# A change to a kernel

A Trainium2 kernel in raw Bass. Each change is traced through the code before it is run; then its result is given, and at the end why.

## The inputs

From the reference program:

~~~python
kernel_name = 'mk_perceiver_d1_seqx_r4_82c844'
~~~

The reference program's inputs, by name, type and shape:

~~~text
x: float32 [1, 256, 512]
ctx_2048: float32 [1, 4096, 512]
L0_xattn_Wq: float32 [512, 512]
L0_xattn_bq: float32 [512]
L0_xattn_Wkv: float32 [512, 1024]
L0_xattn_bkv: float32 [1024]
L0_xattn_Wp: float32 [512, 512]
L0_xattn_bp: float32 [512]
L0_attn_W_D_Q: float32 [512, 384]
L0_attn_W_U_Q: float32 [384, 2048]
L0_attn_W_Q_R: float32 [384, 1024]
L0_attn_W_D_KV: float32 [512, 128]
L0_attn_W_U_K: float32 [128, 2048]
L0_attn_W_K_R: float32 [512, 1024]
L0_attn_W_U_V: float32 [128, 2048]
L0_attn_W_O: float32 [2048, 512]
L0_ffn_w_gate: float32 [2048, 512]
L0_ffn_w_up: float32 [2048, 512]
L0_ffn_w_down: float32 [512, 2048]
~~~

## The kernel

This version passes the check below. Parts that the changes do not touch are left out, as marked.

~~~python
from contextlib import ExitStack
import math
import numpy as np
import concourse.bass as bass
from concourse import mybir
F32 = mybir.dt.float32
BF16 = mybir.dt.bfloat16
I32 = mybir.dt.int32
ALU = mybir.AluOpType
ACT = mybir.ActivationFunctionType
AX = mybir.AxisListType.X
P = 128
D = 512
N = 256
QT = N // P
M = 4096
KC = D // P
H, HD = 16, 32
G = 4
HG = H // G
# ... lines 21 to 26 left out
MAGIC = 12582912.0
EPS = 1e-5
LN255 = math.log(255.0)
BY_DVE = (0,)
NH, DH, DR = 16, 128, 64
DCQ, DCV = 384, 128
QC = DCQ // P
I = 2048
IB = I // P
def build(nc, x, ctxT, wkv, bkvT, wq, bq, wp, bp, wdq, wuq, wqr, wdkv, wuk, wkr, wuv, wo,
          wg, wu, wd, ident, identb, rotate, cosT, sinT, had, out):
    with ExitStack() as es:
        sk_dram = nc.dram_tensor("key_scales", [G, P, P], F32).ap()
# ... lines 40 to 42 left out
        def at(off, shape, dt=F32):
            n = int(np.prod(shape)) * (2 if dt == BF16 else 4)
            ap = arena[:, off // 4:(off + n) // 4]
            if dt != F32:
                ap = ap.bitcast(dt)
            if len(shape) == 2:
                ap = ap.rearrange("p (a b) -> p a b", a=shape[0])
            elif len(shape) == 3:
                ap = ap.rearrange("p (a b c) -> p a b c", a=shape[0], b=shape[1])
            return ap
# ... lines 53 to 57 left out
        o_ctx = place(4 * KC * M)
        o_v32 = place(4 * M)
        o_skb = place(3 * 4 * M // 2)
        o_sc = place(2 * 4 * M)
        o_p = place(2 * M)
# ... lines 63 to 117 left out
        ps = es.enter_context(nc.psum_tensor("ps", [P, 8, 512], F32))
        def sem(name):
            return es.enter_context(nc.semaphore(name))
        ld_ctx = [sem(f"ld_ctx{j}") for j in range(STEPS)]
        ld_wkv = [sem("ld_wk"), sem("ld_wv")]
        ld_x, ld_wq, ld_const, ld_bq = sem("ld_x"), sem("ld_wq"), sem("ld_const"), sem("ld_bq")
        ld_skb = [sem(f"ld_skb{b}") for b in range(3)]
        st_sk = sem("st_sk")
        chain = sem("dve_chain")
        achain = sem("act_chain")
        s_std, s_xn, s_xnT, s_xnTe, s_q, s_qb, s_qT, s_qTe = (sem(n) for n in (
            "std_done", "xn_done", "xnT_psum", "xnT_sbuf", "q_psum", "qb_done", "qT_psum", "qT_sbuf"))
        s_var = sem("var_done")
        kmax, kscale, kinvs = sem("k_max"), sem("k_scale"), sem("k_inverse")
        kproj, kevac, kx, kxu, kbr, kbt, kbe = (sem(n) for n in (
            "k_projected", "k_evacuated", "k_turned", "k_scaled", "k_rounded", "k_back", "k_stored"))
        vscale, vunit, kunit = sem("v_scales"), sem("v_units"), sem("k_units")
        vproj, vevac, vabs, vint, vtr, vst = (sem(n) for n in (
            "v_projected", "v_evacuated", "v_absmax", "v_rounded", "v_turned", "v_stored"))
        skt, sktE = sem("sk_turned"), sem("sk_evacuated")
        scs, scu, mf, eb, ex, pr = (sem(n) for n in (
            "scores_psum", "scores_scaled", "max_done", "exp_bias", "exp_done", "p_rounded"))
        rt, ri = sem("sum_done"), sem("sum_inverse")
        tp, tdve, tact, pv, pvu = (sem(n) for n in (
            "p_turned", "pT_by_dve", "pT_by_act", "pv_psum", "pv_used"))
        off = o_ctx
        mla = {}
        for name, shape in (("dq", [KC, DCQ]), ("dkv", [KC, DCV]), ("kr", [KC, NH * DR]), ("qr", [QC, NH * DR]),
                            ("uk", [NH * DH]), ("uq", [QC, NH * DH]), ("uv", [NH * DH])):
            mla[name] = at(off, shape)
            off += 4 * int(np.prod(shape))
        assert off <= o_skb
# ... lines 150 to 157 stand in the diff
        oTx = at(o_skb + 14336, [G, N])
        xn2 = at(o_skb + 18432, [QT, D])
        xnT2 = at(o_skb + 22528, [KC, N])
        qccT = at(o_skb + 26624, [4, N])
        cos_sb = at(o_skb + 30720, [N])
        sin_sb = at(o_skb + 31744, [N])
        wo_sb = at(o_skb, [NH, D])
        tt = [at(o_skb, [QT, I]), at(o_skb + 16384, [QT, I])]
        rest = o_skb + 32768
        e2 = at(rest, [2, QT, N])
        pT2 = at(rest + 4096, [2, QT, N])
        rtmp = at(rest + 8192, [2, N])
        rot_sb = at(rest + 10240, [P])
        ones = at(rest + 10752, [P])
# ... lines 172 to 182 stand in the diff
        qrT = at(o_p + 49152, [NH // 2, N])
        krT = at(o_p + 57344, [NH // 2, N])
        assert o_p + 65536 <= o_oall
# ... lines 186 to 194 stand in the diff
        wsum = small([12])
        wmean = small([3])
        winv = small([3])
# ... lines 198 to 203 stand in the diff
        oxt, oxe, wpp, oxp, x1s = (sem(n) for n in ("ox_turned", "ox_stored", "wp_scaled", "ox_projected", "x1_done"))
        pj, pja, pjd, rp, rpu = (sem(n) for n in ("job_done", "job_by_act", "job_by_dve", "rotated", "rope_done"))
        sc2, nb2, ex2, pn2, pt2, pe2, av2, as2, wo2 = (sem(n) for n in (
            "scores2", "bias2", "exp2", "p2_scaled", "p2_turned", "p2_stored", "av2", "av2_stored", "wo2_done"))
# ... lines 208 to 217 stand in the diff
        def jobs():
            x_of = lambda k: xnT2[:, k, :]
            q_of = lambda k: qccT[:, k, :]
            c_of = lambda k: qccT[:, QC, :]
            col = lambda name: (lambda k, m: mla[name][:, k, m * P:(m + 1) * P])
            out = [(qccT[:, 0:2, :], [(lambda k, m=m: mla["dq"][:, k, m * P:(m + 1) * P], x_of, KC) for m in (0, 1)]),
                   (qccT[:, 2:4, :], [(lambda k: mla["dq"][:, k, 2 * P:3 * P], x_of, KC),
                                      (lambda k: mla["dkv"][:, k, :], x_of, KC)])]
            out += pairs(krT, col("kr"), x_of, KC, NH // 2)
            out += pairs(qrT, col("qr"), q_of, QC, NH // 2)
            out += pairs(kbT, lambda k, m: mla["uk"][:, m * P:(m + 1) * P], c_of, 1, NH)
            out += pairs(qbT, col("uq"), q_of, QC, NH)
# ... lines 230 to 235 left out
        JOBS = jobs()
        NJ = len(JOBS)
        KR0, QR0, UK0, UQ0, V0 = 2, 6, 10, 18, 26
        NROPE = NH // 2
        need_w = {0: ["dq"], 1: ["dkv"], KR0: ["kr"], QR0: ["qr"], UK0: ["uk"], UQ0: ["uq"], V0: ["uv"]}
# ... lines 241 to 246 left out
        def skb_half(h, half):
            return 2 * h + half
        @block.sync
        def _(sp):
            sp.dma_start(x_sb, x.rearrange("(t p) d -> p t d", p=P)).then_inc(ld_x, 16)
            sp.dma_start(id32[:, :], ident).then_inc(ld_const, 16)
            sp.dma_start(idb[:, :], identb).then_inc(ld_const, 16)
            sp.dma_start(bkv_sb[:, :], bkvT).then_inc(ld_const, 16)
            sp.dma_start(bq_sb, bq.partition_broadcast(P)).then_inc(ld_bq, 16)
            sp.dma_start(wkv_sb[:, 0], wkv[:, 0, 0]).then_inc(ld_wkv[0], 16)
            for j in range(STEPS):
                if j == 1:
                    sp.dma_start(wq_sb, wq).then_inc(ld_wq, 16)
                sp.dma_start(ctx_sb[:, :, j * TOK:(j + 1) * TOK],
                             ctxT.rearrange("(k p) t -> p k t", p=P)[:, :, j * TOK:(j + 1) * TOK]
                             ).then_inc(ld_ctx[j], 16)
            sp.dma_start(wkv_sb[:, 1], wkv[:, 0, 1]).then_inc(ld_wkv[1], 16)
            for g in range(G):
                if g + 1 < G:
                    sp.wait_ge(kproj, STEPS * (g + 1))
                    sp.dma_start(wkv_sb[:, 0], wkv[:, g + 1, 0]).then_inc(ld_wkv[0], 16)
                sp.wait_ge(sktE, g + 1)
                sp.dma_start(sk_dram[g], skT[:, :]).then_inc(st_sk, 16)
                sp.wait_ge(st_sk, 16 * (g + 1))
                for hh in range(HG):
                    for half in range(2):
                        n = skb_half(HG * g + hh, half)
                        if n >= 3:
                            h3, f3 = (n - 3) // 2, (n - 3) % 2
                            sp.wait_ge(scu, NCH * (2 * h3 + 1) + 2 * f3 + 2)
                        src = sk_dram[g].rearrange("(h t) p -> h (t p)", h=HG)[
                            hh:hh + 1, half * (M // 2):(half + 1) * (M // 2)]
                        sp.dma_start(skb[:, n % 3], src.partition_broadcast(P)).then_inc(ld_skb[n % 3], 16)
                    if hh == 0 and g + 1 < G:
                        sp.wait_ge(vproj, STEPS * (g + 1))
                        sp.dma_start(wkv_sb[:, 1], wkv[:, g + 1, 1]).then_inc(ld_wkv[1], 16)
            sp.wait_ge(vproj, STEPS * G)
# ... lines 284 to 296 stand in the diff
            sp.wait_ge(st_out, 16 * QT)
        def proj_bank(n):
            return 4 if n < 2 * STEPS and n % 2 else 7
        def turn_bank(n):
            return 3 if n < STEPS and n % 2 else 5
# ... lines 302 to 304 left out
        def _(pe):
# ... lines 306 to 310 left out
            def turn_latents():
                for t in range(QT):
                    pe.wait_ge(s_xn, t + 1)
                    for k in range(KC):
                        last = pe.transpose(ps[:, t, k * P:(k + 1) * P], xn[:, t, k * P:(k + 1) * P], id32[:, :])
                    last.then_inc(s_xnT, 1)
            def project_queries():
                pe.wait_ge(ld_wq, 16)
                pe.wait_ge(s_xnTe, QT)
                for t in range(QT):
                    for k in range(KC):
                        last = pe.matmul(ps[:, t, :], xnT[:, k, t * P:(t + 1) * P], wq_sb[:, k, :],
                                         start=(k == 0), stop=(k == KC - 1))
# ... lines 324 to 486 left out
                                     start=(g == 0), stop=(g == G - 1))
                last.then_inc(oxp, 1)
            for t in range(QT):
                pe.wait_ge(s_xn, QT + t + 1)
                for k in range(KC):
# ... lines 492 to 519 stand in the diff
                if h >= 2:
                    pe.wait_ge(ex2, h - 1)
                a = DR * (h % 2)
                for t in range(QT):
                    o = ps[:, h % 2, t * N:(t + 1) * N]
                    q = slice(t * P, (t + 1) * P)
                    pe.matmul(o, qbT[:, h, q], kbT[:, h, :], start=True, stop=False)
                    last = pe.matmul(o, qrT[a:a + DR, h // 2, q], krT[a:a + DR, h // 2, :], start=False, stop=True)
                last.then_inc(sc2, 1)
            def turn2(h):
# ... lines 530 to 532 left out
                for kt in range(QT):
                    for t in range(QT):
                        last = pe.transpose(ps[:, 2 + h % 2, kt * N + t * P:kt * N + (t + 1) * P],
                                            e2[:, h % 2, t, kt * P:(kt + 1) * P], id32[:, :])
                last.then_inc(pt2, 1)
            def values2(h):
                pe.wait_ge(pe2, h + 1)
                if h >= 2:
                    pe.wait_ge(as2, h - 1)
# ... lines 542 to 560 stand in the diff
                if 0 <= i - 1 < NH:
                    turn2(i - 1)
                if 0 <= i - 2 < NH:
                    values2(i - 2)
                if 0 <= i - 3 < NH:
                    project2(i - 3)
            pe.wait_ge(ld_const, 64)
            for t in range(QT):
                pe.wait_ge(xis, t + 1)
                for k in range(KC):
# ... lines 571 to 585 stand in the diff
                pe.wait_ge(ue, n + 1)
                if n >= 2:
                    pe.wait_ge(ye, n - 1)
                for b in range(4):
                    last = pe.matmul(ps[:, 6 + n % 2, b * P:(b + 1) * P], uT[:, n % 2, b, :], had_sb,
                                     start=True, stop=True)
                last.then_inc(hp, 1)
            def down(t):
                pe.wait_ge(tie, 2 * t + 2)
                if t == 0:
                    pe.wait_ge(wdr, 4)
                for b in range(IB):
                    last = pe.matmul(ps[:, 2 + t, :], tiT[:, b, t * P:(t + 1) * P],
# ... lines 599 to 606 stand in the diff
                        last = pe.transpose(ps[:, half, :].bitcast(BF16)[:, b * P:(b + 1) * P],
# ... lines 608 to 614 stand in the diff
                    for b in range(4):
                        a = ((n % 4) * 4 + b) * P
                        last = pe.transpose(ps[:, 4 + n % 2, b * P:(b + 1) * P], tt[0][:, t, a:a + P], id32[:, :])
                    last.then_inc(ut, 1)
# ... lines 619 to 629 stand in the diff
        @block.vector
        def _(dve):
            linked = [0]
            def link(ins):
                linked[0] += 1
                ins.then_inc(chain, 1)
                dve.wait_ge(chain, linked[0])
            def round_to(dst, src, mark):
                dve.tensor_scalar(dst, src, MAGIC, -MAGIC, ALU.add, ALU.add).then_inc(mark, 1)
            def layernorm(src, dst, n):
                for t in range(QT):
                    link(dve.bn_stats(stats[:, t, :], src[:, t, :]))
                    link(dve.bn_aggr(mv[:, t, :], stats[:, t, :]))
                dve.tensor_scalar(rstd[:, :], mv[:, :, 1], EPS, None, ALU.add).then_inc(s_var, 1)
                dve.wait_ge(s_std, n + 1)
                link(dve.reciprocal(rstd[:, :], rstd[:, :]))
                for t in range(QT):
                    dve.tensor_scalar(dst[:, t, :], src[:, t, :], mv[:, t, 0:1], rstd[:, t:t + 1],
                                      ALU.subtract, ALU.mult).then_inc(s_xn, 1)
            def round_queries():
                dve.wait_ge(ld_bq, 16)
                for t in range(QT):
                    hs = slice(t * H, (t + 1) * H)
                    dve.wait_ge(s_q, t + 1)
                    link(dve.tensor_tensor(q32[:, t, :], ps[:, t, :], bq_sb, ALU.add))
                    link(dve.tensor_scalar(q32[:, t, :], q32[:, t, :], HD ** -0.5, None, ALU.mult))
                    heads = q32[:, t, :].rearrange("p (h d) -> p h d", h=H)
                    link(dve.tensor_reduce(qmax[:, hs], heads, AX, ALU.max, apply_absolute_value=True))
                    link(dve.tensor_scalar(sq[:, hs], qmax[:, hs], 1.0 / 127.0, 1e-8, ALU.mult, ALU.max))
                    link(dve.reciprocal(qinv[:, hs], sq[:, hs]))
                    link(dve.tensor_scalar(nsq[:, hs], sq[:, hs], -1.0, None, ALU.mult))
                    link(dve.tensor_tensor(heads, heads, qinv[:, hs].unsqueeze(2).broadcast_to([P, H, HD]),
                                           ALU.mult))
# ... lines 663 to 667 left out
            def key_max(g, j):
# ... lines 669 to 674 left out
                dve.tensor_reduce(scale_place(j), turned_keys(n), AX, ALU.max,
                                  apply_absolute_value=True).then_inc(kmax, 1)
# ... lines 677 to 682 left out
            def key_inverse(g, j):
# ... lines 684 to 686 left out
                dve.reciprocal(kinv[:, :].rearrange("p (t h) -> p t h", t=4), scale_place(j)).then_inc(kinvs, 1)
            def key_units(g, j):
# ... lines 689 to 692 left out
                dve.tensor_tensor(k32[:, n % 2, :].rearrange("p (a d) -> p a d", d=HD), turned_keys(n),
                                  kinv[:, :].unsqueeze(2).broadcast_to([P, H, HD]), ALU.mult).then_inc(kxu, 1)
            def max_values(g, j):
# ... lines 696 to 698 left out
                link(dve.tensor_reduce(vmax[:, j:j + 1], v32[:, j * TOK:(j + 1) * TOK], AX, ALU.max,
                                       apply_absolute_value=True))
                if j == STEPS - 1:
                    link(dve.tensor_reduce(sv[:, g:g + 1], vmax[:, :], AX, ALU.max))
                    link(dve.tensor_scalar(sv[:, g:g + 1], sv[:, g:g + 1], 1.0 / 127.0, 1e-8, ALU.mult, ALU.max))
                    dve.reciprocal(vinv[:, g:g + 1], sv[:, g:g + 1]).then_inc(vscale, 1)
            def scale_scores(u, c):
                h, n = u // QT, u * NCH + c
                half = skb_half(h, c // 2)
                dve.wait_ge(ld_skb[half % 3], 16 * (half // 3 + 1))
# ... lines 709 to 719 left out
            def score_max(u):
                dve.wait_ge(scu, (u + 1) * NCH)
                dve.tensor_reduce(mfin[:, u % 2:u % 2 + 1], smax[:, u % 2, :], AX, ALU.max).then_inc(mf, 1)
            def exp_bias(u):
# ... lines 724 to 727 left out
                dve.tensor_scalar(ebias[:, u % 2:u % 2 + 1], mfin[:, u % 2:u % 2 + 1], nsq[:, i:i + 1], LN255,
                                  ALU.mult, ALU.add).then_inc(eb, 1)
            def exp_sum(u):
                dve.tensor_tensor(rtot[:, u:u + 1], rsum[:, u, 0:1], rsum[:, u, 1:2], ALU.add).then_inc(rt, 1)
            def out_scale(u):
                dve.wait_ge(rt, u + 1)
                dve.reciprocal(rinv[:, u:u + 1], rtot[:, u:u + 1]).then_inc(ri, 1)
# ... lines 735 to 746 left out
            def store_out(u):
# ... lines 748 to 750 left out
                dve.tensor_scalar(o_all[:, t, h * HD:(h + 1) * HD], ps[:, 6, 0:HD], rinv[:, u:u + 1], None,
                                  ALU.mult).then_inc(pvu, 1)
# ... lines 753 to 795 left out
            for g in range(G):
                dve.tensor_scalar(wp_sb[:, g, :], wp_sb[:, g, :], sv[:, g:g + 1], None, ALU.mult).then_inc(wpp, 1)
            for t in range(QT):
                link(dve.tensor_tensor(xr[:, t, :], xr[:, t, :], bp_sb, ALU.add))
            for t in range(QT):
# ... lines 801 to 840 stand in the diff
            for i in range(NH + 3):
                if i < NH:
                    dve.wait_ge(sc2, i + 1)
                    if i >= 2:
                        dve.wait_ge(ex2, i - 1)
                    link(dve.tensor_reduce(nmax2[:, i % 2, :], ps[:, i % 2, :].rearrange("p (t k) -> p t k", t=QT),
                                           AX, ALU.max))
                    dve.tensor_scalar(nmax2[:, i % 2, :], nmax2[:, i % 2, :], -DH ** -0.5, None,
                                      ALU.mult).then_inc(nb2, 1)
                h = i - 1
                if 0 <= h < NH:
                    dve.wait_ge(ex2, h + 1)
                    link(dve.reciprocal(sum2[:, h % 2, :], sum2[:, h % 2, :]))
                    for t in range(QT):
                        ins = dve.tensor_scalar(e2[:, h % 2, t, :], e2[:, h % 2, t, :], sum2[:, h % 2, t:t + 1],
                                                None, ALU.mult)
                    ins.then_inc(pn2, 1)
# ... lines 858 to 917 stand in the diff
                                         ALU.mult, ALU.add).then_inc(fin, 1)
        @block.gpsimd
        def _(pool):
            def round_keys(g, j):
# ... lines 922 to 926 left out
                pool.tensor_scalar(k, k, 1.0, MAGIC, ALU.mult, ALU.add).then_inc(kunit, 1)
# ... lines 928 to 930 left out
                pool.tensor_scalar(kb[:, n % 2, :], k, 1.0, -MAGIC, ALU.mult, ALU.add).then_inc(kbr, 1)
            def round_values(g, c):
# ... lines 933 to 935 left out
                pool.tensor_scalar(v, v, vinv[:, g:g + 1], MAGIC, ALU.mult, ALU.add).then_inc(vunit, 1)
# ... lines 937 to 939 left out
                pool.tensor_scalar(vb[:, c % 2, :], v, 1.0, -MAGIC, ALU.mult, ALU.add).then_inc(vint, 1)
# ... lines 941 to 946 left out
                    round_keys(todo[0][0], todo[0][1] - 1)
                    round_keys(todo[0][0], todo[0][1])
                if 0 <= s < UNITS and s % SLOTS == 0:
                    round_values(s // SLOTS, 3)
# ... lines 951 to 957 stand in the diff
                pool.wait_ge(wdch, n + 2)
# ... lines 959 to 965 stand in the diff
                act.wait_ge(s_var, n + 1)
                act.activation(rstd[:, :], rstd[:, :], ACT.Sqrt).then_inc(s_std, 1)
            def store_latents():
                for t in range(QT):
                    act.wait_ge(s_xnT, t + 1)
                    act.activation(xnT[:, :, t * P:(t + 1) * P], ps[:, t, :].rearrange("p (k a) -> p k a", k=KC),
                                   ACT.Copy).then_inc(s_xnTe, 1)
            def store_queries():
                act.wait_ge(s_qT, 1)
                act.activation(qT.rearrange("p g (t a) -> p g t a", t=QT),
                               ps[:, 2, :].bitcast(BF16).rearrange("p (t g a) -> p g t a", t=QT, g=G),
                               ACT.Copy).then_inc(s_qTe, 1)
            def store_projection(g, t):
# ... lines 979 to 981 left out
                if t < STEPS:
# ... lines 983 to 985 left out
                    act.activation(k32[:, n % 2, :], ps[:, bank, :], ACT.Identity,
                                   bias=bkv_sb[:, g:g + 1]).then_inc(kevac, 1)
                else:
# ... lines 989 to 991 left out
                    act.activation(v32[:, j * TOK:(j + 1) * TOK], ps[:, bank, :], ACT.Identity,
                                   bias=bkv_sb[:, G + g:G + g + 1]).then_inc(vevac, 1)
            def store_keys(g, t):
                if 2 <= t <= STEPS + 1:
# ... lines 996 to 998 left out
                    act.activation(kT[:, g % 2, (t - 2) * TOK:(t - 1) * TOK],
                                   ps[:, 6, :].bitcast(BF16)[:, 0:TOK], ACT.Copy).then_inc(kbe, 1)
                if t == STEPS + 3:
# ... lines 1002 to 1004 left out
                    act.activation(skT[:, :], ps[:, 6, 0:P], ACT.Copy).then_inc(sktE, 1)
            def exponentials(u, half):
                i = (u % QT) * H + u // QT
                act.wait_ge(eb, u + 1)
                part = sc[:, u % 2, half * (M // 2):(half + 1) * (M // 2)]
                act.activation(part, part, ACT.Exp, bias=ebias[:, u % 2:u % 2 + 1],
                               scale=sq[:, i:i + 1], accum_out=rsum[:, u, half:half + 1]).then_inc(ex, 1)
            def store_pT(u, q):
# ... lines 1013 to 1015 left out
                act.activation(pT[:, 8 * q:8 * q + 8, :].rearrange("p a b -> p (a b)"),
                               ps[:, p_bank(u, q), :].bitcast(BF16), ACT.Copy).then_inc(tact, 1)
            def store_values(g, c):
# ... lines 1019 to 1021 left out
                act.activation(vI[:, g % 2, 8 * c:8 * c + 8, :].rearrange("p a b -> p (a b)"),
                               ps[:, 6, :].bitcast(BF16), ACT.Copy).then_inc(vst, 1)
# ... lines 1024 to 1058 left out
            act.dma_start(cos_sb, cosT).then_inc(ld_rope, 16)
            act.dma_start(sin_sb, sinT).then_inc(ld_rope, 16)
            act.wait_ge(pr, UNITS)
            act.dma_start(rot_sb, rotate).then_inc(ld_rope, 16)
            act.dma_start(had_sb, had).then_inc(ld_const, 16)
            for t in range(QT):
                act.wait_ge(oxt, t + 1)
                act.activation(oTx[:, :, t * P:(t + 1) * P], ps[:, t, :].rearrange("p (k a) -> p k a", k=G),
                               ACT.Copy).then_inc(oxe, 1)
            std(1)
            for t in range(QT):
# ... lines 1070 to 1082 stand in the diff
                    if i >= 2:
                        act.wait_ge(pt2, i - 1)
                    for t in range(QT):
                        ins = act.activation(e2[:, i % 2, t, :], ps[:, i % 2, t * N:(t + 1) * N], ACT.Exp,
                                             bias=nmax2[:, i % 2, t:t + 1], scale=DH ** -0.5,
                                             accum_out=sum2[:, i % 2, t:t + 1])
                    ins.then_inc(ex2, 1)
                h = i - 1
                if h >= 0:
                    act.wait_ge(pt2, h + 1)
                    if h >= 2:
# ... lines 1094 to 1099 stand in the diff
                act.activation(xiT[:, :, t * P:(t + 1) * P],
                               ps[:, 4 + t, :].bitcast(BF16)[:, 0:D].rearrange("p (k a) -> p k a", k=KC),
                               ACT.Copy).then_inc(xie, 1)
# ... lines 1103 to 1120 stand in the diff
                               scale=I ** -0.5).then_inc(ye, 1)
            for n in range(8):
                act.wait_ge(ut, n + 1)
                if n >= 2:
                    act.wait_ge(hp, n - 1)
                act.activation(uT[:, n % 2, :, :], ps[:, 4 + n % 2, :].rearrange("p (a b) -> p a b", a=4),
                               ACT.Copy).then_inc(ue, 1)
# ... lines 1128 to 1130 left out
            for t in range(QT):
                for half in range(2):
                    act.wait_ge(tit, 2 * t + half + 1)
                    act.activation(tiT[:, 8 * half:8 * half + 8, t * P:(t + 1) * P],
                                   ps[:, half, :].bitcast(BF16).rearrange("p (a b) -> p a b", a=8),
                                   ACT.Copy).then_inc(tie, 1)
def constants():
    f = np.float32
    inv = (1.0 / f(10000.0) ** (np.arange(0, DR, 2, dtype=f) / f(DR))).astype(f)
    ang = np.arange(N, dtype=f)[:, None] * inv[None, :]
# ... lines 1141 to 1148 left out
    had = np.ones((1, 1), f)
# ... lines 1150 to 1153 left out
def kernel(x, ctx_2048, L0_xattn_Wq, L0_xattn_bq, L0_xattn_Wkv, L0_xattn_bkv, L0_xattn_Wp, L0_xattn_bp,
# ... lines 1155 to 1164 left out
    arrays = dict(
# ... lines 1166 to 1171 left out
        wd=rows(np.asarray(L0_ffn_w_down).T).reshape(P, 4, 2048), ident=c["ident"],
# ... lines 1173 to 1175 left out
    ins, fed = {}, {}
    for name, a in arrays.items():
        a = np.ascontiguousarray(a)
        fed["in_" + name] = a
        ins[name] = nc.dram_tensor("in_" + name, a.shape, mybir.dt.from_np(a.dtype), kind="ExternalInput").ap()
# ... lines 1181 to 1184 left out
~~~

## The check

Each version is built for the chip and then run in the instruction-level simulator with its race detector on. The run must end, and the outputs must be finite and agree with the reference within bounds. A version can fail by a data race, a semaphore race, a deadlock, NaN or inf, wrong values, a read of memory that it has not written, or a refusal by the build. The simulator fills memory that was never written with NaN and refuses most reads of bytes that still belong to an earlier tile. The race detector takes semaphore waits and drains, with what follows from them, as order. Queue order serves between TensorE's matmuls and transposes, except in the row-tile case below; on another engine it does not order a compute instruction's write after an earlier compute instruction's read, whatever the distance. It also counts as data races, when nothing orders them, two engines on one PSUM bank and 32-partition quadrant, reads included; two matmuls from different row tiles of one tiling mode into one bank and quadrant; and two Pool instructions in which different Q7 cores both read or both write the same 16 partitions, the cores being counted from each operand's start partition. A wait on an engine's compute instruction covers its earlier compute instructions. Most reads of SBUF or PSUM bytes last written under another tensor's name are refused, padding included.

## Change 1, to the kernel above

~~~diff
--- before.py
+++ after.py
@@ -150,8 +150,10 @@
         WCH = 2048
         wg32 = at(o_ctx + 8192, [KC, I])
         wu32 = at(o_ctx + 8192 + 32768, [KC, I])
-        wgb = [at(o_ctx + 8192 * k, [I], BF16) for k in range(KC)]
-        wub = [at(o_ctx + 32768 + 8192 * k, [I], BF16) for k in range(KC)]
+        wgb = [at(o_ctx + o, [I], BF16) for o in (0, 4096, 8192, 12288)]
+        wub = [at(o_ctx + o, [I], BF16) for o in (73728, 77824, 40960, 45056)]
+        wdb = [at(o_ctx + 57344 + 4096 * k, [WCH], BF16) for k in range(4)]
+        wd32 = [at(o_ctx + o, [WCH]) for o in (16384, 24576, 32768, 49152)]
         wp_sb = at(o_skb, [G, D])
         bp_sb = at(o_skb + 8192, [D])
         xr = at(o_skb + 10240, [QT, D])
@@ -172,11 +174,12 @@
         had_sb = at(rest + 11264, [P])
         xi = at(rest + 11776, [QT, D], BF16)
         xiT = at(rest + 13824, [KC, N], BF16)
-        sil = at(rest + 15872, [2, D])
+        sil = at(rest + 15872, [4, D])
+        junk = at(rest + 15872, [WCH])
         uT = at(rest + 19968, [2, 4, P])
         tiT = at(rest, [IB, N], BF16)
         xn3 = pT2.rearrange("p a b c -> p (a b c)").rearrange("p (a b) -> p a b", a=QT)
-        assert rest + 24064 <= o_p
+        assert rest + 24064 <= o_p and o_ctx + 73728 + 8192 <= o_skb
         qbT = at(o_p, [NH, N])
         v2 = at(o_p + 16384, [QT, NH * DH])
         kbT = at(o_p + 32768, [NH, N])
@@ -186,9 +189,6 @@
         oT2 = qbT
         y_sb = at(o_p, [QT, I])
         ti = at(o_p + 16384, [QT, I], BF16)
-        wd32 = at(o_p + 32768, [4, WCH])
-        wdb = [at(o_p + 24576 + 8192 * k, [WCH], BF16) for k in range(4)]
-        ti_f32 = at(o_p + 16384, [2 * WCH])
         x1 = o_all
         nmax2 = small([2, QT])
         sum2 = small([2, QT])
@@ -198,6 +198,8 @@
         amax = small([QT])
         ascale = small([QT])
         deq = small([3, QT])
+        MEAN_AT = (0, 6, 12)
+        BF = 84
         ld_a = {n: sem("ld_w_" + n) for n in mla}
         ld_xr, ld_wp, ld_rope = sem("ld_xr"), sem("ld_wp"), sem("ld_rope")
         ld_wo, ld_g, ld_u, ld_d = sem("ld_wo"), sem("ld_gate"), sem("ld_up"), sem("ld_down")
@@ -208,10 +210,27 @@
         ones_s, wgs, wum, gq = sem("ones_set"), sem("w_summed"), sem("w_mean"), sem("gate_up_rounded")
         xis, xit, xie, gp, ga, gd = (sem(n) for n in (
             "xi_done", "xi_turned", "xi_stored", "gate_up_psum", "silu_done", "gated"))
-        wda, wdm, wdsc, wdr, wdch = sem("down_abs"), sem("down_mean_psum"), sem("down_scale"), sem("down_rounded"), sem("pool_chain")
+        wdsc, wdr, wdch, tern = sem("down_scale"), sem("down_rounded"), sem("pool_chain"), sem("ternary_steps")
+        fwp, bfd, bfp = sem("butterflies_by_pool"), sem("butterfly_steps"), sem("butterfly_steps_by_pool")
         fw, ut, ue, hp, ye, tis, tit, tie, dn, fin, st_out = (sem(n) for n in (
             "butterflies", "u_turned", "u_stored", "had_psum", "y_stored", "ti_done", "ti_turned", "ti_stored",
             "down_psum", "x3_done", "st_out"))
+        def rope_after(n):
+            r = n - (UQ0 - 1)
+            return r if 0 <= r < NROPE else None
+        def rope_raw(r):
+            return JOBS[KR0 + r][0]
+        def butterflies(eng, t, cols, mark, done):
+            for stage in range(4):
+                src, dst = tt[stage % 2], tt[(stage + 1) % 2]
+                a, b = (m[:, t, :].rearrange("p (n two m w) -> p n two m w", two=2, m=1 << stage, w=P)
+                        for m in (src, dst))
+                eng.tensor_tensor(b[:, :, 0, :, cols], a[:, :, 0, :, cols], a[:, :, 1, :, cols],
+                                  ALU.add).then_inc(mark, 1)
+                eng.tensor_tensor(b[:, :, 1, :, cols], a[:, :, 0, :, cols], a[:, :, 1, :, cols],
+                                  ALU.subtract).then_inc(mark, 1)
+                eng.wait_ge(mark, 8 * t + 2 * stage + 2)
+            eng.sem_inc(done, 1)
         def pairs(dst, w, src, kc, blocks):
             return [(dst[:, b:b + 2, :], [(lambda k, m=m: w(k, m), src, kc) for m in (b, b + 1)])
                     for b in range(0, blocks, 2)]
@@ -284,13 +303,15 @@
             sp.wait_ge(vint, NCH * G)
             for name, src in (("dq", wdq), ("dkv", wdkv), ("kr", wkr), ("qr", wqr), ("uk", wuk), ("uq", wuq), ("uv", wuv)):
                 sp.dma_start(mla[name], src).then_inc(ld_a[name], 16)
+            sp.wait_ge(pj, UQ0)
+            sp.dma_start(wg32, wg).then_inc(ld_g, 16)
             sp.wait_ge(pj, NJ)
-            sp.dma_start(wg32, wg).then_inc(ld_g, 16)
             sp.wait_ge(rpu, NROPE)
             sp.dma_start(wo_sb, wo).then_inc(ld_wo, 16)
             sp.dma_start(wu32, wu).then_inc(ld_u, 16)
-            sp.wait_ge(sc2, NH)
-            sp.dma_start(wd32, wd).then_inc(ld_d, 16)
+            for k in range(4):
+                sp.wait_ge(tern, 3 * (KC if k < 3 else KC + 2))
+                sp.dma_start(wd32[k], wd[:, k]).then_inc(ld_d, 16)
             for t in range(QT):
                 sp.wait_ge(fin, t + 1)
                 sp.dma_start(out.rearrange("(t p) d -> t p d", p=P)[t], x1[:, t, :]).then_inc(st_out, 16)
@@ -492,28 +513,32 @@
                     last = pe.transpose(ps[:, 4 + t, k * P:(k + 1) * P], xn2[:, t, k * P:(k + 1) * P], id32[:, :])
                 last.then_inc(s_xnT, 1)
             pe.wait_ge(s_xnTe, 2 * QT)
+            pe.wait_ge(ld_rope, 48)
             for n, (dst, products) in enumerate(JOBS):
                 for name in need_w.get(n, []):
                     pe.wait_ge(ld_a[name], 16)
                 if n == QR0:
                     pe.wait_ge(pja, 1)
                     pe.wait_ge(pjd, 1)
-                if n >= 8:
-                    pe.wait_ge(pjd if n % 2 else pja, (n - 8) // 2 + 1)
+                if n >= 6:
+                    pe.wait_ge(pjd if n % 2 else pja, (n - 6) // 2 + 1)
                 width = 512 // len(products)
                 for b, (lhs, rhs, kc) in enumerate(products):
                     for k in range(kc):
-                        last = pe.matmul(ps[:, n % 8, b * width:(b + 1) * width], lhs(k), rhs(k),
+                        last = pe.matmul(ps[:, n % 6, b * width:(b + 1) * width], lhs(k), rhs(k),
                                          start=(k == 0), stop=(k == kc - 1))
                 last.then_inc(pj, 1)
-            pe.wait_ge(ld_rope, 48)
+                r = rope_after(n)
+                if r is not None:
+                    pe.wait_ge(pjd if r % 2 else pja, (KR0 + r) // 2 + 1)
+                    if r >= 2:
+                        pe.wait_ge(rpu, r - 1)
+                    for b in range(2):
+                        last = pe.matmul(ps[:, 6 + r % 2, b * N:(b + 1) * N], rot_sb, rope_raw(r)[:, b, :],
+                                         start=True, stop=True)
+                    last.then_inc(rp, 1)
             pe.wait_ge(pja, NJ // 2)
             pe.wait_ge(pjd, NJ // 2)
-            for r in range(NROPE):
-                raw = (krT if r < NROPE // 2 else qrT)[:, 2 * (r % (NROPE // 2)):2 * (r % (NROPE // 2)) + 2, :]
-                for b in range(2):
-                    last = pe.matmul(ps[:, r, b * N:(b + 1) * N], rot_sb, raw[:, b, :], start=True, stop=True)
-                last.then_inc(rp, 1)
             def scores2(h):
                 if h == 0:
                     pe.wait_ge(rpu, NROPE)
@@ -542,19 +567,19 @@
                 for kt in range(QT):
                     last = pe.matmul(ps[:, 4 + h % 2, 0:N], v2[:, kt, h * DH:(h + 1) * DH], pT2[:, h % 2, kt, :],
                                      start=(kt == 0), stop=(kt == QT - 1))
-                if h == 8:
-                    pe.wait_ge(wgs, 8)
+                if h in MEAN_AT:
+                    a = MEAN_AT.index(h)
+                    pe.wait_ge(wgs, 4 * (a + 1))
                     pe.wait_ge(ones_s, 1)
-                    last = pe.matmul(ps[:, 4, N:N + 8], ones, wsum[:, 0:8], start=True, stop=True)
+                    last = pe.matmul(ps[:, 4, N:N + 4], ones, wsum[:, 4 * a:4 * a + 4], start=True, stop=True)
                 last.then_inc(av2, 1)
             def project2(h):
                 pe.wait_ge(as2, h + 1)
                 if h == 0:
                     pe.wait_ge(ld_wo, 16)
                 for t in range(QT):
-                    last = pe.matmul(ps[:, 6 + t, :], oT2[:, h, t * P:(t + 1) * P], wo_sb[:, h, :],
-                                     start=(h == 0), stop=(h == NH - 1))
-                last.then_inc(wo2, 1)
+                    pe.matmul(ps[:, 6 + t, :], oT2[:, h, t * P:(t + 1) * P], wo_sb[:, h, :],
+                              start=(h == 0), stop=(h == NH - 1)).then_inc(wo2, 1)
             for i in range(NH + 3):
                 if i < NH:
                     scores2(i)
@@ -571,15 +596,15 @@
                     last = pe.transpose(ps[:, 4 + t, :].bitcast(BF16)[:, k * P:(k + 1) * P],
                                         xi[:, t, k * P:(k + 1) * P], idb[:, :])
                 last.then_inc(xit, 1)
-            pe.wait_ge(gq, 8)
+            pe.wait_ge(tern, 24)
             pe.wait_ge(xie, QT)
             for n in range(QT * 4):
                 t, c = n // 4, n % 4
-                if n >= 2:
-                    pe.wait_ge(gd, n - 1)
+                if n >= 4:
+                    pe.wait_ge(gd, n - 3)
                 for b, w in ((0, wgb), (1, wub)):
                     for k in range(KC):
-                        last = pe.matmul(ps[:, 2 * b + n % 2, :], xiT[:, k, t * P:(t + 1) * P],
+                        last = pe.matmul(ps[:, 4 * b + n % 4, :], xiT[:, k, t * P:(t + 1) * P],
                                          w[k][:, c * 512:(c + 1) * 512], start=(k == 0), stop=(k == KC - 1))
                 last.then_inc(gp, 1)
             def hadamard(n):
@@ -599,8 +624,8 @@
                                      wdb[b // 4][:, (b % 4) * D:(b % 4 + 1) * D], start=(b == 0), stop=(b == IB - 1))
                 last.then_inc(dn, 1)
             def turn_ti(t):
-                pe.wait_ge(tis, t + 1)
                 for half in range(2):
+                    pe.wait_ge(tis, 2 * t + half + 1)
                     if t:
                         pe.wait_ge(tie, half + 1)
                     for b in range(8):
@@ -608,7 +633,9 @@
                                             ti[:, t, (8 * half + b) * P:(8 * half + b + 1) * P], idb[:, :])
                     last.then_inc(tit, 1)
             for t in range(QT):
+                pe.wait_ge(gd, 8)
                 pe.wait_ge(fw, t + 1)
+                pe.wait_ge(fwp, t + 1)
                 for n in range(4 * t, 4 * t + 4):
                     if n >= 2:
                         pe.wait_ge(ue, n - 1)
@@ -619,11 +646,6 @@
                     if n > 4 * t:
                         hadamard(n - 1)
                 hadamard(4 * t + 3)
-                if t == 0:
-                    pe.wait_ge(wda, 1)
-                    pe.wait_ge(gd, 8)
-                    pe.matmul(ps[:, 0, 0:1], ones, wsum[:, 8:9], start=True, stop=True).then_inc(wdm, 1)
-            pe.wait_ge(wdsc, 1)
             for t in range(QT):
                 turn_ti(t)
                 down(t)
@@ -801,40 +823,41 @@
                 dve.wait_ge(oxp, t + 1)
                 link(dve.tensor_tensor(x1[:, t, :], ps[:, 2 + t, :], xr[:, t, :], ALU.add))
             layernorm(x1, xn2, 1)
-            for n in range(1, NJ, 2):
-                dst, products = JOBS[n]
-                dve.wait_ge(pj, n + 1)
-                if len(products) == 2:
-                    dve.tensor_copy(dst, ps[:, n % 8, :].rearrange("p (a b) -> p a b", a=2)).then_inc(pjd, 1)
-                else:
-                    dve.tensor_copy(dst, ps[:, n % 8, :]).then_inc(pjd, 1)
             dve.memset(ones, 1.0).then_inc(ones_s, 1)
-            dve.wait_ge(ld_rope, 48)
-            for r in range(NROPE):
-                raw = (krT if r < NROPE // 2 else qrT)[:, 2 * (r % (NROPE // 2)):2 * (r % (NROPE // 2)) + 2, :]
+            def rope(r):
+                raw = rope_raw(r)
                 dve.wait_ge(rp, r + 1)
-                link(dve.tensor_tensor(rtmp, ps[:, r, :].rearrange("p (a b) -> p a b", a=2),
+                link(dve.tensor_tensor(rtmp, ps[:, 6 + r % 2, :].rearrange("p (a b) -> p a b", a=2),
                                        sin_sb.unsqueeze(1).broadcast_to([P, 2, N]), ALU.mult))
                 link(dve.tensor_tensor(raw, raw, cos_sb.unsqueeze(1).broadcast_to([P, 2, N]), ALU.mult))
                 link(dve.tensor_tensor(raw, raw, rtmp, ALU.add))
                 dve.sem_inc(rpu, 1)
-            def weights_chunk(i):
-                k = i % KC
-                w = (wg32, wu32)[i % 8 // KC][:, k, :]
-                if i < 8:
-                    if k == 0:
-                        dve.wait_ge((ld_g, ld_u)[i // KC], 16)
-                    dve.tensor_reduce(wsum[:, i:i + 1], w, AX, ALU.add, apply_absolute_value=True).then_inc(wgs, 1)
+            for n in range(NJ):
+                dst, products = JOBS[n]
+                if n % 2:
+                    dve.wait_ge(pj, n + 1)
+                    if len(products) == 2:
+                        dve.tensor_copy(dst, ps[:, n % 6, :].rearrange("p (a b) -> p a b", a=2)).then_inc(pjd, 1)
+                    else:
+                        dve.tensor_copy(dst, ps[:, n % 6, :]).then_inc(pjd, 1)
+                if n == UQ0 - 1:
+                    dve.wait_ge(ld_rope, 48)
+                if rope_after(n) is not None:
+                    rope(rope_after(n))
+            def ternary(i):
+                c, step = i // 3, i % 3
+                a, k = c // KC, c % KC
+                w = (wg32, wu32)[a][:, k, :]
+                if i:
+                    dve.wait_ge(tern, i)
+                if i % 12 == 0:
+                    dve.wait_ge(wgs, 4 * (a + 1))
+                if step == 0:
+                    dve.tensor_scalar(w, w, winv[:, a:a + 1], MAGIC, ALU.mult, ALU.add).then_inc(tern, 1)
+                elif step == 1:
+                    dve.tensor_scalar(w, w, MAGIC + 1.0, MAGIC - 1.0, ALU.min, ALU.max).then_inc(tern, 1)
                 else:
-                    a = (i - 8) // KC
-                    ternary(w, (wgb, wub)[a][k], winv[:, a:a + 1], gq)
-            def ternary(w, dst, inv, mark):
-                link(dve.tensor_scalar(w, w, inv, MAGIC, ALU.mult, ALU.add))
-                link(dve.tensor_scalar(w, w, MAGIC + 1.0, MAGIC - 1.0, ALU.min, ALU.max))
-                dve.tensor_scalar(dst, w, -MAGIC, None, ALU.add).then_inc(mark, 1)
-                dve.wait_ge(mark, mark_count[0] + 1)
-                mark_count[0] += 1
-            mark_count = [0]
+                    dve.tensor_scalar((wgb, wub)[a][k], w, -MAGIC, None, ALU.add).then_inc(tern, 1)
             def mean_of(a, total):
                 link(dve.tensor_scalar(wmean[:, a:a + 1], total, 1.0 / (I * D), EPS, ALU.mult, ALU.max))
                 link(dve.reciprocal(winv[:, a:a + 1], wmean[:, a:a + 1]))
@@ -858,60 +881,61 @@
                 h = i - 2
                 if 0 <= h < NH:
                     dve.wait_ge(av2, h + 1)
-                    if h == 8:
-                        for a in range(2):
-                            link(dve.tensor_reduce(wmean[:, a:a + 1], ps[:, 4, N + 4 * a:N + 4 * a + 4], AX, ALU.add))
-                            mean_of(a, wmean[:, a:a + 1])
+                    if h in MEAN_AT:
+                        a = MEAN_AT.index(h)
+                        link(dve.tensor_reduce(wmean[:, a:a + 1], ps[:, 4, N:N + 4], AX, ALU.add))
+                        mean_of(a, wmean[:, a:a + 1])
+                        if a == 2:
+                            dve.sem_inc(wdsc, 1)
                     dve.tensor_copy(oT2[:, h, :], ps[:, 4 + h % 2, 0:N]).then_inc(as2, 1)
-                if i < 8 or i >= 11:
-                    weights_chunk(i if i < 8 else i - 3)
-            def quantise(src, dst, mark, t, clip_tmp):
-                link(dve.tensor_reduce(amax[:, t:t + 1], src, AX, ALU.max, apply_absolute_value=True))
-                link(dve.tensor_scalar(amax[:, t:t + 1], amax[:, t:t + 1], EPS, None, ALU.max))
-                link(dve.reciprocal(ascale[:, t:t + 1], amax[:, t:t + 1]))
-                link(dve.tensor_scalar(ascale[:, t:t + 1], ascale[:, t:t + 1], 128.0, None, ALU.mult))
-                link(dve.tensor_scalar(src, src, ascale[:, t:t + 1], MAGIC, ALU.mult, ALU.add))
-                link(dve.tensor_scalar(src, src, MAGIC + 127.0, MAGIC - 128.0, ALU.min, ALU.max))
-                dve.tensor_scalar(dst, src, -MAGIC, None, ALU.add).then_inc(mark, 1)
-            for t in range(QT):
-                dve.wait_ge(wo2, NH)
-                link(dve.tensor_tensor(x1[:, t, :], x1[:, t, :], ps[:, 6 + t, :], ALU.add))
+                if 3 <= i < 15:
+                    ternary(2 * (i - 3))
+                    ternary(2 * (i - 3) + 1)
+            def scales_of(c):
+                link(dve.tensor_scalar(amax[:, c], amax[:, c], EPS, 1.0 / 128.0, ALU.max, ALU.mult))
+                link(dve.reciprocal(ascale[:, c], amax[:, c]))
+            def to_units(src, t):
+                return dve.tensor_scalar(src, src, ascale[:, t:t + 1], MAGIC, ALU.mult, ALU.add)
+            def clip(dst, src):
+                return dve.tensor_scalar(dst, src, MAGIC + 127.0, -MAGIC, ALU.min, ALU.add)
+            dve.wait_ge(wo2, QT * NH)
+            for t in range(QT):
+                ins = dve.tensor_tensor(x1[:, t, :], x1[:, t, :], ps[:, 6 + t, :], ALU.add)
+            link(ins)
             layernorm(x1, xn3, 2)
             dve.wait_ge(s_xn, 3 * QT)
             for t in range(QT):
-                quantise(xn3[:, t, :], xi[:, t, :], xis, t, None)
+                ins = dve.tensor_reduce(amax[:, t:t + 1], xn3[:, t, :], AX, ALU.max, apply_absolute_value=True)
+            link(ins)
+            scales_of(slice(0, QT))
+            for t in range(QT):
+                ins = to_units(xn3[:, t, :], t)
+            link(ins)
+            for t in range(QT):
+                clip(xi[:, t, :], xn3[:, t, :]).then_inc(xis, 1)
             for a in range(2):
-                link(dve.tensor_scalar(deq[:, a, :], amax[:, :], wmean[:, a:a + 1], 1.0 / 128.0, ALU.mult, ALU.mult))
+                ins = dve.tensor_scalar(deq[:, a, :], amax[:, :], wmean[:, a:a + 1], None, ALU.mult)
+            link(ins)
             dve.sem_inc(wum, 1)
-            def butterflies(t):
-                for stage in range(4):
-                    src, dst = tt[stage % 2], tt[(stage + 1) % 2]
-                    w = P << stage
-                    a = src[:, t, :].rearrange("p (n two w) -> p n two w", two=2, w=w)
-                    b = dst[:, t, :].rearrange("p (n two w) -> p n two w", two=2, w=w)
-                    dve.tensor_tensor(b[:, :, 0, :], a[:, :, 0, :], a[:, :, 1, :], ALU.add)
-                    ins = dve.tensor_tensor(b[:, :, 1, :], a[:, :, 0, :], a[:, :, 1, :], ALU.subtract)
-                    if stage < 3:
-                        link(ins)
-                ins.then_inc(fw, 1)
-            for t in range(QT):
-                for n in range(4 * t, 4 * t + 4):
-                    c = n % 4
-                    dve.wait_ge(ga, n + 1)
-                    ins = dve.scalar_tensor_tensor(tt[0][:, t, c * 512:(c + 1) * 512], ps[:, 2 + n % 2, :],
-                                                   deq[:, 1, t:t + 1], sil[:, n % 2, :], ALU.mult, ALU.mult)
-                    ins.then_inc(gd, 1)
+            def gated(n):
+                t, c = n // 4, n % 4
+                dve.wait_ge(ga, n + 1)
+                dve.scalar_tensor_tensor(tt[0][:, t, c * 512:(c + 1) * 512], ps[:, 4 + n % 4, :],
+                                         deq[:, 1, t:t + 1], sil[:, n % 4, :], ALU.mult, ALU.mult).then_inc(gd, 1)
+            for t in range(QT):
+                for c in range(4):
+                    gated(4 * t + c)
                 dve.wait_ge(gd, 4 * t + 4)
-                butterflies(t)
-            dve.wait_ge(wdm, 1)
-            link(dve.tensor_copy(wmean[:, 2:3], ps[:, 0, 0:1]))
-            mean_of(2, wmean[:, 2:3])
-            dve.sem_inc(wdsc, 1)
+                butterflies(dve, t, slice(0, BF), bfd, fw)
             for t in range(QT):
                 dve.wait_ge(ye, 4 * t + 4)
-                quantise(y_sb[:, t, :], ti[:, t, :], tis, t, None)
-                link(dve.tensor_scalar(deq[:, 2, t:t + 1], amax[:, t:t + 1], wmean[:, 2:3], 1.0 / 128.0,
-                                       ALU.mult, ALU.mult))
+                link(dve.tensor_reduce(amax[:, t:t + 1], y_sb[:, t, :], AX, ALU.max, apply_absolute_value=True))
+                scales_of(slice(t, t + 1))
+                link(to_units(y_sb[:, t, :], t))
+                for half in range(2):
+                    part = slice(half * I // 2, (half + 1) * I // 2)
+                    clip(ti[:, t, part], y_sb[:, t, part]).then_inc(tis, 1)
+                link(dve.tensor_scalar(deq[:, 2, t:t + 1], amax[:, t:t + 1], wmean[:, 2:3], None, ALU.mult))
             for t in range(QT):
                 dve.wait_ge(dn, t + 1)
                 dve.scalar_tensor_tensor(x1[:, t, :], ps[:, 2 + t, :], deq[:, 2, t:t + 1], x1[:, t, :],
@@ -951,7 +975,7 @@
             n = 0
             pool.wait_ge(wdsc, 1)
             for k in range(4):
-                w = wd32[:, k, :]
+                w = wd32[k]
                 pool.tensor_scalar(w, w, winv[:, 2:3], MAGIC, ALU.mult, ALU.add).then_inc(wdch, 1)
                 pool.wait_ge(wdch, n + 1)
                 pool.tensor_scalar(w, w, MAGIC + 1.0, MAGIC - 1.0, ALU.min, ALU.max).then_inc(wdch, 1)
@@ -959,7 +983,11 @@
                 n += 2
                 if k:
                     pool.wait_ge(wdr, k)
+                pool.wait_ge(tern, 3 * (KC + (3 if k < 2 else 4)))
                 pool.tensor_scalar(wdb[k], w, 1.0, -MAGIC, ALU.mult, ALU.add).then_inc(wdr, 1)
+            for t in range(QT):
+                pool.wait_ge(gd, 4 * t + 4)
+                butterflies(pool, t, slice(BF, P), bfp, fwp)
         @block.scalar
         def _(act):
             def std(n):
@@ -1070,13 +1098,20 @@
                 act.wait_ge(s_xnT, QT + t + 1)
                 act.activation(xnT2[:, :, t * P:(t + 1) * P], ps[:, 4 + t, :].rearrange("p (k a) -> p k a", k=KC),
                                ACT.Copy).then_inc(s_xnTe, 1)
+            def abs_sum(w, column):
+                if column:
+                    act.wait_ge(wgs, column)
+                act.activation(junk, w, ACT.Abs, accum_out=wsum[:, column:column + 1]).then_inc(wgs, 1)
             for n in range(0, NJ, 2):
                 dst, products = JOBS[n]
                 act.wait_ge(pj, n + 1)
                 if len(products) == 2:
-                    act.activation(dst, ps[:, n % 8, :].rearrange("p (a b) -> p a b", a=2), ACT.Copy).then_inc(pja, 1)
+                    act.activation(dst, ps[:, n % 6, :].rearrange("p (a b) -> p a b", a=2), ACT.Copy).then_inc(pja, 1)
                 else:
-                    act.activation(dst, ps[:, n % 8, :], ACT.Copy).then_inc(pja, 1)
+                    act.activation(dst, ps[:, n % 6, :], ACT.Copy).then_inc(pja, 1)
+                if n in (V0 - 2, V0):
+                    act.wait_ge(ld_g, 16)
+                    abs_sum(wg32[:, (n - V0 + 2) // 2, :], (n - V0 + 2) // 2)
             for i in range(NH + 1):
                 if i < NH:
                     act.wait_ge(nb2, i + 1)
@@ -1094,6 +1129,14 @@
                         act.wait_ge(av2, h - 1)
                     act.activation(pT2[:, h % 2, :, :], ps[:, 2 + h % 2, :].rearrange("p (a b) -> p a b", a=QT),
                                    ACT.Copy).then_inc(pe2, 1)
+                if i < 2:
+                    abs_sum(wg32[:, 2 + i, :], 2 + i)
+                elif 3 <= i < 7:
+                    act.wait_ge(ld_u, 16)
+                    abs_sum(wu32[:, i - 3, :], KC + i - 3)
+                elif 10 <= i < 14:
+                    act.wait_ge(ld_d, 16 * (i - 9))
+                    abs_sum(wd32[i - 10], 2 * KC + i - 10)
             std(2)
             for t in range(QT):
                 act.wait_ge(xit, t + 1)
@@ -1103,18 +1146,10 @@
             act.wait_ge(wum, 1)
             for n in range(QT * 4):
                 act.wait_ge(gp, n + 1)
-                if n >= 2:
-                    act.wait_ge(gd, n - 1)
-                act.activation(sil[:, n % 2, :], ps[:, n % 2, :], ACT.Silu,
+                if n >= 4:
+                    act.wait_ge(gd, n - 3)
+                act.activation(sil[:, n % 4, :], ps[:, n % 4, :], ACT.Silu,
                                scale=deq[:, 0, n // 4:n // 4 + 1]).then_inc(ga, 1)
-            act.wait_ge(ld_d, 16)
-            act.wait_ge(gp, QT * 4)
-            act.activation(y_sb.rearrange("p a b -> p (a b)"), wd32[:, 0:2, :].rearrange("p a b -> p (a b)"), ACT.Abs,
-                           accum_out=wsum[:, 9:10]).then_inc(achain, 1)
-            act.activation(ti_f32, wd32[:, 2:4, :].rearrange("p a b -> p (a b)"), ACT.Abs,
-                           accum_out=wsum[:, 10:11]).then_inc(achain, 1)
-            act.wait_ge(achain, 2)
-            act.activation(wsum[:, 8:9], wsum[:, 9:10], ACT.Identity, bias=wsum[:, 10:11]).then_inc(wda, 1)
             def store_y(n):
                 act.wait_ge(hp, n + 1)
                 act.activation(y_sb[:, n // 4, (n % 4) * 512:(n % 4 + 1) * 512], ps[:, 6 + n % 2, :], ACT.Copy,
~~~

### Trace

1. Hunks in order.
   - Layout: `wdb` and `wd32` move to offsets from `o_ctx`, and `wgb` and `wub`, already there, get new ones. `sil` becomes [4, D], and `junk` shares its bytes.
   - `MEAN_AT`, `BF`, and semaphores `tern`, `fwp`, `bfd`, `bfp` are new. `butterflies` now takes an engine and a column range.
   - SP: `wg` loads after `pj` 18. `wd` becomes four DMAs on `ld_d`, gated by `tern`.
   - PE: projection jobs use six banks, with rope interleaved in banks 6 and 7. There are three mean matmuls, `wo2` rises per matmul, gate/up uses eight banks, and `turn_ti` goes by halves.
   - DVE: rope inside the job loop, `ternary`, new quantisation, split butterflies.
   - Pool: `wdb` waits on `tern`, then columns 84..127 of the butterflies.
   - ACT: `abs_sum` for twelve columns, `sil` in four slots.

2. Early `wg` load. Relative to `o_ctx`: dq 0..6144, dkv ..8192, kr ..24576, qr ..36864, uk ..45056, uq ..69632, uv ..77824. `wg32` covers 8192..40960, touching kr, qr and uk. Does `sp.wait_ge(pj, UQ0)` cover them? `pj` 18 means jobs 0..17, and uk ends at job 17. uq starts at 45056, outside. `wu32` (40960..73728) waits for `pj` NJ. Closed.

3. Six banks. Job 6 waits `pja` 1 (job 0), job 7 waits `pjd` 1 (job 1), and job 33 waits `pjd` 14 (job 27). Each is the job six earlier. Banks 4 and 5 held the latent transposes, closed by `pe.wait_ge(s_xnTe, 2 * QT)`.

4. Rope. `rope_after` gives r = 0 at n = 17 and r = 7 at n = 24. For r = 0, PE waits `pja` 2 (job 2); for r = 1, `pjd` 2 (job 3); for r = 7, `pjd` 5 (job 9). Slot 6 + r % 2 is reused after `rpu` r - 1, which is rope r - 2. DVE copies job 17 before waiting for `rp` 1, and PE posts `pj` 18 before that rotation, so there is no cycle. `scores2(0)` waits for `rpu` 8.

5. Sums and means. ACT makes columns 0 and 1 at jobs 24 and 26, 2 and 3 at i = 0, 1, 4..7 at i = 3..6, and 8..11 at i = 10..13. Each waits `wgs` for its predecessor, which orders `junk`. PE needs 4 at h = 0 (i = 2), 8 at h = 6 (i = 8) and 12 at h = 12 (i = 14). All three heads are even, so bank 4 is right. The mean columns N..N+3 are read before `as2` releases the bank. The earlier value group has finished when the new `start=True` clears bits, and that clears no data.

6. Ternary. Iterations i = 3..14 give steps 0..23, each waiting for `tern` i. `tern` is 12 after i = 8, 18 after i = 11 and 24 after i = 14. `wgb[2]` and `wgb[3]` lie on wg chunk 0, already consumed. `wub[2]` and `wub[3]` lie on wu chunk 0, consumed at 15 while they are written at 21 and 24. `wub[0]` and `wub[1]` (73728..81920) lie on dead uv and value bytes and end exactly at the asserted bound.

7. Down weights. `wd32[0..2]` at 16384, 24576 and 32768 are wg chunks 1..3, free at `tern` 12. `wd32[3]` at 49152 is wu chunk 1, free at 18. `wdb[0..1]` lie on wu chunk 2 (21) and `wdb[2..3]` on chunk 3 (24), which matches the Pool waits. The destination placement closes.

8. Completion of those loads. SP runs `sp.wait_ge(tern, 3 * (KC if k < 3 else KC + 2))`, then `sp.dma_start(wd32[k], wd[:, k]).then_inc(ld_d, 16)`. For k = 0, 1, 2 the wait value is 12 each time, so three DMAs are issued back to back. No wait for one stands before the next. ACT at i = 10 runs `act.wait_ge(ld_d, 16 * (i - 9))`, value 16, then reads `wd32[0]`; at i = 11 it waits for 32 and reads `wd32[1]`.
   Can 16 be met without DMA 0? The Trainium skill's DMA page says completion is not FIFO per issuing engine, and that two in-flight DMAs sharing a semaphore can fill each other's count. Increments of DMAs 0, 1 and 2 can all meet the wait for 16. Does any other line order DMA 0 before DMA 1? SP has none between them, and ACT's earlier waits in that loop concern `nb2`, `pt2`, `av2`, `wgs` and `ld_u`. DMA 3 is held for `tern` 18 but also lacks a wait on the first three; only the wait for 64 is a full count. So the waits for 16 and 32, and 48 if DMA 3 is out, are ambiguous.

9. Is another shared DMA semaphore waited on partially? `ld_rope` is waited at 48, its whole count; `st_out` at 16 * QT, whole; `ld_skb` has one semaphore per slot; `ld_ctx` one per step. The partial waits on `ld_d` are new.

10. Deadlock around `ld_d`. ACT at i = 13 wants 64, which needs `tern` 18 from DVE i = 11. DVE i = 11 needs `sc2` 12 and `ex2` of at most 11, both produced before ACT i = 13. No cycle.

11. Gate and up. Banks n % 4 and 4 + n % 4 are reused after `gd` n - 3. `sil` spans rest+15872..24064 and overlaps `uT` at rest+19968. Can ACT store `uT` while `gated` reads `sil`? `pe.wait_ge(gd, 8)` precedes every `ut`, so this closes. `junk` before `sil` is ordered by PE's wait for `wgs` 12, then `gp`.

12. Butterflies. At stage 1 the view is n = 4, m = 2, w = 84 or 44, three free dimensions, a shape the `s3s3d3` layout holds. DVE uses columns 0..83 and Pool 84..127, disjoint bytes. Each stage waits for mark 8t + 2stage + 2, and stage 3 ends in `tt[0]`. PE waits for both `fw` and `fwp`. Pool's operands are SBUF on the same partitions.

13. Quantisation. `amax` becomes max/128, `ascale` is 128/max, and `deq` drops its 1/128, which is consistent. Dropping the lower clamp costs nothing, as values round to at least about -128. `tis` reaches 2 per t, as PE expects. `wo2` reaches 32 = QT * NH.

14. Weighing. The only fault found is step 8: three DMAs in flight on `ld_d` with partial waits at 16 and 32. It does not depend on data, since the missing order is structural. The same gap leaves ACT's read of `wd32[0]` unordered against its DMA, but the primary form is a wait that different increments can meet. The forecast is a semaphore race at ACT's wait on `ld_d`. What remains uncertain is whether the detector treats one queue's DMAs as ordered.

Verdict before the run: it fails with a semaphore race (chance of passing: 17 in 100).

### Result

The version failed with a semaphore race.

~~~text
SemaphoreRace: Activation (I-7647) waits for semaphore $176 ld_down >= 16, which can be met by SP (I-169) (incremented it to 16) and also by SP (I-173) (incremented it to 48): on hardware the wait may pass after either.
~~~

## Trying a fix

Step 8 found this fault: ACT's `act.wait_ge(ld_d, 16 * (i - 9))` is the reported wait for 16, which SP's `I-169` or the later `I-173` can meet. Because `tern` is unchanged for k = 0, 1, 2, SP itself must wait for each earlier load.

~~~diff
--- before.py
+++ after.py
@@ -312,4 +312,6 @@
             for k in range(4):
                 sp.wait_ge(tern, 3 * (KC if k < 3 else KC + 2))
+                if k:
+                    sp.wait_ge(ld_d, 16 * k)
                 sp.dma_start(wd32[k], wd[:, k]).then_inc(ld_d, 16)
             for t in range(QT):
~~~

Before load k, SP waits for 16 * k, the total of all earlier loads. Their increments therefore precede those of load k, so the waits for 16, 32 and 48 each have one meaning, and 64 is the whole count. No semaphore or byte is added. The loads depend on nothing that ACT does later, so the new waits form no cycle. The main risk is a second fault hidden later, in the split butterflies or the left-out lines. Chance of passing: 78 in 100.

The patched version passed the check.

The pass confirms that SP's wait for each earlier load orders the counts on `ld_d`; the patched version was not run on a chip. It cures the fault and gives up the overlap of the first three down-weight loads. "SP itself must wait" is too strong: a semaphore for each load, with the `ld_d` waits in `act` changed to match, would also mend it and keep the overlap.

## Why change 1 failed

The deciding rule is in the message, and the Trainium skill's DMA page gives it too: completion is not FIFO per issuing engine, and where DMAs in flight share a semaphore, a wait for less than their total can pass before the earlier one has landed. Before the change, a single `wd32` DMA carried `ld_d`, waited at its full count.

A chip would be exposed too: the page records stale partitions on trn2 from this pattern. Here they could corrupt the absolute sum behind `winv[:, 2:3]` and `wmean[:, 2:3]`. This kernel was not run on a chip.

The trace in hindsight. Step 8 decided it, with the repeated `tern` value, the back-to-back DMAs and the partial waits. The recounts hold: job 33 waits for `pjd` 14 (job 27), `tern` stands at 12, 18 and 24 after i = 8, 11 and 14, and `sil` ends at rest+24064. The result settles step 14's doubt for this wait: the detector does not take the increments of DMAs in flight together on one queue and one semaphore as landing in order. The unordered read of `wd32[0]` that step 14 adds is the same gap, and the patched version's SP waits close it. Its pass also supports, in the simulator, the closings in steps 2 to 7 and 10 to 13.

To carry over. When one load is split into several DMAs so that a consumer can start on the first part, check whether two can be in flight on one semaphore while a wait asks for less than their total; if so, give each its own semaphore, or wait for the earlier ones' full count before issuing the next.
